# A change to a kernel

A Trainium2 kernel in raw Bass. Each change is traced through the code before it is run; then its result is given, and at the end why.

## The inputs

The reference program's inputs, by name, type and shape:

~~~text
L0_attn_x: float32 [16, 512, 128]
L0_attn_qkv_w: float32 [384, 128]
L0_attn_qkv_b: float32 [384]
L0_attn_proj_w: float32 [128, 128]
L0_attn_proj_b: float32 [128]
L0_ffn_router_w: float32 [160, 128]
L0_ffn_expert_bias: float32 [160]
L0_ffn_w_gate: float32 [160, 64, 128]
L0_ffn_w_down: float32 [160, 128, 64]
L0_ffn_w_gate_shared: float32 [64, 128]
L0_ffn_w_down_shared: float32 [128, 64]
L0_c: float32 [16, 128]
L0_wmod: float32 [128, 768]
~~~

## The kernel

This version passes the check below. Parts that the changes do not touch are left out, as marked.

~~~python
from contextlib import ExitStack
import concourse.bass as bass
import concourse.mybir as mybir
from concourse.alu_op_type import AluOpType as ALU
F32, BF16, I32, U32 = mybir.dt.float32, mybir.dt.bfloat16, mybir.dt.int32, mybir.dt.uint32
ACT = mybir.ActivationFunctionType
AX = mybir.AxisListType
P = 128
NB, S, D = 16, 512, 128
NT = S // P
H, HD = 16, 8
NE, TOPK, INTER = 160, 8, 64
GRP = 4
LATE = 14
SPAN = S * TOPK // P
NPAGE1 = NE + LATE * SPAN
NPAGE = 2 * NE + NB * SPAN
NGRP1, NGRP = NPAGE1 // GRP, NPAGE // GRP
PCOL1 = -(-LATE * SPAN // P)
PCOL = PCOL1 - (-(NB - LATE) * SPAN // P)
SLOTS = 8
MAXROW = 48
Q_RUNS = ((0, (0, 0, 0)), (3, (1, 1)), (5, (2,)))
K_RUNS = ((0, (0, 1, 2)), (3, (0, 1)), (5, (0,)))
EPS = 1e-5
SCALE = 1.0 / HD ** 0.5
NEG = -3.0e38
WROW = INTER + D
PACK = GRP * INTER + GRP * D // 2
TAKEN = float(2 ** 18)
TILES = 8
DEEP = 10
SLOT = 3
SWITCH = 28
PUTS = 64
class Events:
    def __init__(self, sem, names):
        self.sem, self.names, self.k = sem, names, 0
    def done(self, ins, name):
        assert self.names[self.k % len(self.names)] == name, (name, self.names[self.k % len(self.names)])
        self.k += 1
        ins.then_inc(self.sem, 1)
    def wait(self, eng, name, n):
        wait(eng, self.sem, n * len(self.names) + self.names.index(name) + 1)
def wait(eng, sem, value):
    if value > 0:
        eng.wait_ge(sem, value)
def merge(*streams):
    timed = []
    for order, (steps, start, end, *lag) in enumerate(streams):
        share = (end - start) / len(steps)
        for k, step in enumerate(steps):
            for j, (name, f) in enumerate(step.items()):
                at = start + share * (k + 0.5 + j * (lag[0] if lag else 0.9) / max(len(step) - 1, 1))
                timed.append((at, order, k, j, {name: f}))
    return [t[-1] for t in sorted(timed, key=lambda t: t[:4])]
def run(eng_name, eng, steps):
    for step in steps:
        if eng_name in step:
            step[eng_name](eng)
def build(nc, x, wts, brow, wexp, wpack, wds, const, constb, restb, out):
    with ExitStack() as ctx:
        def sb(name, shape, dt=F32):
            return ctx.enter_context(nc.sbuf_tensor(name, shape, dt))
        def sem(name):
            return ctx.enter_context(nc.semaphore(name))
        qd = nc.dram_tensor("q_stacks", (NB, 2, 64, 8 * S), BF16, kind="Internal").ap()
        kd = nc.dram_tensor("k_stacks", (NB, 2, 64, 8 * S), BF16, kind="Internal").ap()
        pages = nc.dram_tensor("pages", (NPAGE * P, D), F32, kind="Internal").ap()
        results = nc.dram_tensor("results", (NPAGE * P, D), F32, kind="Internal").ap()
        eb_d = nc.dram_tensor("eb_parts", (1, 3 * NE), BF16, kind="Internal").ap()
        ends_d = nc.dram_tensor("page_ends", (1, NB * NE), F32, kind="Internal").ap()
        table_d = nc.dram_tensor("page_table", (PCOL * P,), I32, kind="Internal").ap()
        nw = wts.shape[1]
        w_all = sb("w_all", [P, nw])
        col = {}
        at = 0
        for name, width in (("wq", D), ("wqr", D), ("wk", D), ("wkr", D), ("wv", D), ("wp", D), ("rw", NE),
                            ("wmod", 6 * D), ("cT", NB), ("wgs", INTER), ("bq", 1), ("bqr", 1), ("bk", 1),
                            ("bkr", 1), ("bp", 1), ("bv", 1)):
            col[name] = w_all[:, at:at + width]
            at += width
        assert at == nw
        eb_row = sb("eb_row", [1, NE])
        eb_part = sb("eb_part", [3, NE], BF16)
        wds_sb = sb("wds_sb", [P, D])
        c_all = sb("c_all", [P, const.shape[1]])
        cosT, sinT = c_all[:, 0:S], c_all[:, S:2 * S]
        ident = c_all[:, 2 * S:2 * S + P]
        iota_e = c_all[:, 2 * S + P:2 * S + P + NE]
        page_no = c_all[:, 2 * S + P + NE:2 * S + P + NE + PCOL]
        cb_all = sb("cb_all", [P, 10 * P], BF16)
        identb, upper, onesb, pick_lo, pick_hi, late = (cb_all[:, i * P:(i + 1) * P] for i in range(6))
        mask_w = cb_all[:, 6 * P:10 * P]
        shelf = sb("shelf", [P, 10, S], BF16)
        part = {"q": shelf[:, 0:3, :], "k": shelf[:, 3:6, :]}
        masked, rest_rows = shelf[:, 6:8, :], shelf[:, 8:10, :]
        work = sb("work", [P, 6, S])
        ones_row = sb("ones_row", [1, P])
        zero_row = sb("zero_row", [1, NE])
        mhalf = sb("mhalf", [P, NT])
        silu_c = sb("silu_c", [P, NB])
        sig_c = sb("sig_c", [P, NB])
        mod = sb("mod", [P, 6, NB])
        gsign = sb("gsign", [P, 2, NB])
        gabs = sb("gabs", [P, 2, NB])
        gneg = sb("gneg", [P, 2, NB])
        ga_bp = sb("ga_bp", [P, NB])
        bpv = sb("bpv", [P, 1])
        xr = sb("xr", [P, NB * NT, D])
        vh = sb("vh", [P, NB, S])
        qm = sb("qm", [P, 2, 2, S], BF16)
        km = sb("km", [P, 2, 2, S], BF16)
        qe = sb("qe", [P, 2, 2, S], BF16)
        ke = sb("ke", [P, 2, 2, S], BF16)
        prob = sb("prob", [P, 20, S])
        v_ext = sb("v_ext", [P, NT, H, 32])
        stat = sb("stat", [P, NT, 6])
        mv = sb("mv", [P, NT, 2])
        var = sb("var", [P, NT])
        rstd = sb("rstd", [P, NT])
        xn = work[:, 0, :].rearrange("p (t d) -> p t d", d=D)
        hT, rest, full, rot_a, rot_b = (work[:, k, :] for k in range(1, 6))
        rmax = sb("rmax", [P, 2, 8, NT])
        rmax_rest = sb("rmax_rest", [P, 64])
        rmax_part = sb("rmax_part", [P, 3, 64], BF16)
        rmax_T = sb("rmax_T", [64, 3 * P], BF16)
        oT = sb("oT", [P, 2, S])
        rden = sb("rden", [P, NT, 4])
        onorm = sb("onorm", [P, NT, D])
        on_att = sb("on_att", [P, 2, S])
        onT, att = on_att[:, 0, :], on_att[:, 1, :]
        stat2 = sb("stat2", [P, NT, 6])
        mv2 = sb("mv2", [P, NT, 2])
        var2 = sb("var2", [P, NT])
        rstd2 = sb("rstd2", [P, NT])
        xn2 = sb("xn2", [P, NT, D])
        h2T = sb("h2T", [P, S])
        h2 = sb("h2", [P, NT, D])
        logit = sb("logit", [P, NT, NE])
        free_rows = sb("free_rows", [P, GRP, D])
        logit_cut = on_att[:, :, :].rearrange("p a t -> p (a t)")[:, 0:NT * NE].rearrange("p (t k) -> p t k", k=NE)
        chosen = sb("chosen", [P, NT, NE], BF16)
        v8 = sb("v8", [P, NT, TOPK])
        i8 = sb("i8", [P, NT, TOPK], U32)
        j8 = sb("j8", [P, NT, TOPK], U32)
        hit = sb("hit", [P, NT, TOPK, TOPK])
        pos8 = sb("pos8", [P, NT, TOPK])
        sg = sb("sg", [P, NT, TOPK])
        sg_sum = sb("sg_sum", [P, NT])
        pos_s = sb("pos_s", [P, NT * TOPK], U32)
        pos_all = sb("pos_all", [P, NB, NT * TOPK], U32)
        wts_all = sb("wts_all", [P, NB, NT * TOPK])
        step_p = sb("step_p", [P, 2, NE])
        place = xn2[:, :, :].rearrange("p t d -> p (t d)")[:, 0:2 * NE].rearrange("p (t k) -> p t k", k=NE)
        junk = on_att[:, :, :].rearrange("p a t -> p (a t)").bitcast(BF16)[:, 0:TOPK * NE] \
            .rearrange("p (k e) -> p k e", k=TOPK)
        page_bc = sb("page_bc", [P, 2, NE])
        rows = sb("rows", [1, 2, 2, NE])
        filled = sb("filled", [1, NE], BF16)
        fill = sb("fill", [1, NE])
        total = sb("total", [1, NE])
        newp_i = sb("newp_i", [1, NE], I32)
        newp = sb("newp", [1, NE])
        endp = sb("endp", [1, 2, NE])
        curd = sb("curd", [1, NE])
        bank = [ctx.enter_context(nc.psum_tensor(f"bank{i}", [P, 512], F32)) for i in range(8)]
        MX, ST, PV, MA, MB = bank[0:2], bank[2:5], bank[5], bank[6], bank[7]
        s_w, s_const, s_x, s_zero, s_set, s_zfill, s_rest = (
            sem(n) for n in ("s_w", "s_const", "s_x", "s_zero", "s_set", "s_zfill", "s_rest"))
        s_modd, s_modp, s_moda = sem("s_modd"), sem("s_modp"), sem("s_moda")
        s_eb, s_ebd = sem("s_eb"), sem("s_ebd")
        pre_d = Events(sem("pre_d"), ["stats", "aggr", "var", "xn", "q_a", "q_b", "q", "k_a", "k_b", "k"])
        pre_g = Events(sem("pre_g"), ["rstd", "q_rest", "q_3", "k_rest", "k_3"])
        pre_a = Events(sem("pre_a"), ["hT", "q_1", "q_2", "k_1", "v", "k_2"])
        pre_p = Events(sem("pre_p"), ["T", "q_a", "q_b", "k_a", "k_b", "v"])
        s_store = {"q": sem("s_store_q"), "k": sem("s_store_k")}
        s_mxp, s_mxd = sem("s_mxp"), sem("s_mxd")
        fin_d = Events(sem("fin_d"), ["m1", "rest", "m2", "m3"])
        s_finp, s_fina, s_mstore = sem("s_finp"), sem("s_fina"), sem("s_mstore")
        s_ldm = [sem(f"s_ldm{c}") for c in range(4)]
        s_lde = [sem(f"s_lde{c}") for c in range(4)]
        s_exp, s_exa = sem("s_exp"), sem("s_exa")
        s_pv, s_ov, s_ot, s_rd, s_on, s_vx = (sem(n) for n in ("s_pv", "s_ov", "s_ot", "s_rd", "s_on", "s_vx"))
        post_p = Events(sem("post_p"), ["onT", "proj", "attT", "h2T", "log0", "log1", "cnt", "bc", "z0", "z1", "h2"])
        post_a = Events(sem("post_a"), ["onT", "att", "h2T", "h2T_keep", "log0", "log1", "sig", "bc", "h2"])
        post_d = Events(sem("post_d"), ["x1", "stats", "aggr", "var", "xn", "v8", "i8", "cut", "chosen",
                                        "w1", "w2", "w3", "w4", "w5", "total", "newp_i", "newp", "endp", "curd0", "jump", "filled", "fill",
                                        "curd1", "curd2", "open",
                                        "step0", "zs0", "place0", "pos0", "at0", "step1", "zs1", "place1", "pos1", "at1",
                                        "pos_s", "pos_all", "wts", "same"])
        post_g = Events(sem("post_g"), ["rstd", "hit", "four", "two", "wts"])
        s_scat = sem("s_scat")
        s_ends = sem("s_ends")
        s_tab, s_tabd, s_pos = [sem("s_tab1"), sem("s_tab2")], [sem("s_tabd1"), sem("s_tabd2")], sem("s_pos")
        s_new = sem("s_new")
        SETDONE = 7
        eb_all = logit[0:1, 0:2, :].rearrange("p t k -> p (t k)").bitcast(BF16)[:, 0:3 * NE]
        eb_cut = [eb_all[:, k * NE:(k + 1) * NE] for k in range(3)]
        eb_left = logit[0:1, 2, :]
        def plain_rows(e, n):
            for w, d in enumerate((qd, kd)):
                e.dma_start(d[bass.ds(n, 1), :, MAXROW:64].rearrange("o a r (g t) -> (r g) (o a) t", t=S),
                            rest_rows[:, w:w + 1, :].broadcast_to([P, 2, S])).then_inc(s_rest, 16)
        setup = [
            {"sp": lambda e: [
                e.dma_start(xr[:, 0:NT, :], x[0].rearrange("(t p) d -> p t d", p=P)).then_inc(s_x, 16),
                e.dma_start(w_all[:, :], wts).then_inc(s_w, 16),
                e.dma_start(c_all[:, :], const).then_inc(s_const, 16),
                e.dma_start(cb_all[:, :], constb).then_inc(s_const, 16),
                e.dma_start(eb_row[:, :], brow).then_inc(s_const, 16),
                e.dma_start(wds_sb[:, :], wds).then_inc(s_const, 16),
                e.dma_start(rest_rows[:, :, :].rearrange("p w t -> p (w t)"), restb).then_inc(s_const, 16),
                e.wait_ge(s_set, SETDONE - 1),
                [clear(e, z) for z in range(ZSET)],
                e.wait_ge(s_const, 80),
                plain_rows(e, 0),
                e.wait_ge(s_x, 16),
                e.dma_start(xr[:, NT:2 * NT, :], x[1].rearrange("(t p) d -> p t d", p=P)).then_inc(s_x, 16)]},
            {"pool": lambda e: [
                e.memset(v_ext[:, :, :, :], 0.0).then_inc(s_zero, 1),
                e.wait_ge(s_zero, 1),
                e.memset(v_ext[:, :, :, HD:HD + 1], 1.0).then_inc(s_zero, 1)],
             "dve": lambda e: [
                e.memset(mhalf[:, :], -0.5).then_inc(s_set, 1),
                e.memset(ones_row[:, :], 1.0).then_inc(s_set, 1),
                e.memset(zero_row[:, :], 0.0).then_inc(s_set, 1),
                e.memset(fill[:, :], 0.0).then_inc(s_set, 1),
                e.memset(endp[:, 1, :], float(NE)).then_inc(s_set, 1),
                e.memset(free_rows[:, :, :], 0.0).then_inc(s_set, 1)]},
            {"act": lambda e: [e.wait_ge(s_w, 16),
                               e.activation(sig_c[:, :], col["cT"], ACT.Exp, scale=-1.0).then_inc(s_moda, 1)]},
            {"dve": lambda e: [e.wait_ge(s_moda, 1),
                               e.tensor_scalar(sig_c[:, :], sig_c[:, :], 1.0, None, ALU.add).then_inc(s_modd, 1),
                               e.wait_ge(s_modd, 1),
# ... lines 236 to 274 left out
        MODDONE = 11
        def xtile(n, t):
            return xr[:, bass.ds(n * NT + t, 1), :].rearrange("p o d -> p (o d)")
        def seq(n):
            return xr[:, bass.ds(n * NT, NT), :]
        def mcol(j, n):
            return mod[:, j, bass.ds(n, 1)]
        def x_loads(first, last):
            return [{"sp": lambda e: e.dma_start(
                xr[:, first * NT:last * NT, :].rearrange("p (n t) d -> p n t d", t=NT),
                x[first:last].rearrange("n (t p) d -> p n t d", p=P)).then_inc(s_x, 16)}]
        ZG = 4
        ZN = SPAN // GRP // ZG
# ... lines 288 to 290 left out
        def second(n):
            return Z2 * min(n, LATE) // LATE
        def zeros(n):
            return Z0 + ZN * n + second(n) if n < LATE else Z1 + Z2
        def clear(e, z):
            dst = pages[bass.ds(z * (ZG * GRP * P), ZG * GRP * P), :].rearrange("(b p r) c -> p b (r c)", b=ZG, p=P)
            src = free_rows[:, :, :].rearrange("p (o r) c -> p o (r c)", o=1).broadcast_to([P, ZG, GRP * D])
            e.dma_start(dst, src).then_inc(s_zfill, 16)
        X_DONE = {0: 16, 1: 32, 2: 48, 4: 64, 9: 80}
        ZSET = 5
        def first_clears():
            return [{"sp": lambda e, z=z: clear(e, z)} for z in range(Z0)]
        def clears(n):
            own = range(Z0 + ZN * (n - 1), Z0 + ZN * n) if n < LATE else range(0)
            return [{"sp": lambda e, z=z: clear(e, z)}
                    for z in [*own, *range(Z1 + second(n - 1), Z1 + second(n))]]
# ... lines 307 to 321 left out
            def rs(e):
                pre_d.wait(e, "var", n)
                if n == 0:
                    e.wait_ge(s_set, 1)
                pre_g.done(e.tensor_tensor(rstd[:, :], var[:, :], mhalf[:, :], ALU.pow), "rstd")
# ... lines 327 to 346 left out
            def modulate(e):
                pre_p.wait(e, "T", n)
                if n == 0:
                    e.wait_ge(s_modd, MODDONE)
                pre_a.done(e.activation(hT[:, :], MA[:, :], ACT.Identity, bias=mcol(0, n), scale=mcol(1, n)), "hT")
# ... lines 352 to 355 left out
                def proj_a(e, w=w, prev=prev):
                    if prev is None:
                        pre_a.wait(e, "hT", n)
                    else:
                        pre_d.wait(e, prev + "_b", n)
                    pre_p.done(e.matmul(MA[:, :], col["w" + w], hT[:, :], start=True, stop=True), w + "_a")
                def rope_a(e, w=w):
                    pre_p.wait(e, w + "_a", n)
                    if w == "k":
                        pre_d.wait(e, "q", n)
                    pre_d.done(e.scalar_tensor_tensor(out=rot_a[:, :], in0=MA[:, :], scalar=col["b" + w], in1=cosT,
                                                      op0=ALU.add, op1=ALU.mult), w + "_a")
                def proj_b(e, w=w):
                    pre_d.wait(e, w + "_a", n)
                    pre_p.done(e.matmul(MA[:, :], col["w" + w + "r"], hT[:, :], start=True, stop=True), w + "_b")
                def rope_b(e, w=w):
                    pre_p.wait(e, w + "_b", n)
                    pre_d.done(e.scalar_tensor_tensor(out=rot_b[:, :], in0=MA[:, :], scalar=col["b" + w + "r"],
                                                      in1=sinT, op0=ALU.add, op1=ALU.mult), w + "_b")
                def turned(e, w=w):
                    pre_d.wait(e, w + "_b", n)
                    pre_g.wait(e, "k_rest" if w == "q" else "q_rest", n - 1 if w == "q" else n)
                    pre_d.done(e.tensor_tensor(full[:, :], rot_a[:, :], rot_b[:, :], ALU.add), w)
                def part1(e, w=w):
                    pre_d.wait(e, w, n)
                    wait(e, s_store[w], 16 * 6 * n)
                    pre_a.done(e.activation(part[w][:, 0, :], full[:, :], ACT.Identity), w + "_1")
                def rest1(e, w=w):
                    pre_a.wait(e, w + "_1", n)
                    pre_g.wait(e, "k_3" if w == "q" else "q_3", n - 1 if w == "q" else n)
                    pre_g.done(e.tensor_tensor(rest[:, :], full[:, :], part[w][:, 0, :], ALU.subtract),
                               w + "_rest")
                def part2(e, w=w):
                    pre_g.wait(e, w + "_rest", n)
                    pre_a.done(e.activation(part[w][:, 1, :], rest[:, :], ACT.Identity), w + "_2")
                def part3(e, w=w):
                    pre_a.wait(e, w + "_2", n)
                    pre_g.done(e.tensor_tensor(part[w][:, 2, :], rest[:, :], part[w][:, 1, :], ALU.subtract),
                               w + "_3")
# ... lines 395 to 409 left out
            def v_proj(e):
                pre_d.wait(e, "k_b", n)
                for t in range(NT):
                    last = e.matmul(MA[:, t * P:(t + 1) * P], hT[:, t * P:(t + 1) * P], col["wv"],
                                    start=True, stop=True)
                pre_p.done(last, "v")
            def v_keep(e):
                pre_p.wait(e, "v", n)
                pre_a.done(e.activation(vh[:, bass.ds(n, 1), :].rearrange("p o t -> p (o t)"), MA[:, :],
                                        ACT.Identity), "v")
# ... lines 420 to 422 left out
        UNITS = 10
        def unit_half(u, pieces):
            if u >= 8:
                return [(0,) + pieces[2][0], (1,) + pieces[2][1]]
            return [(u // 4,) + p for p in pieces[u % 4 // 2]]
        MAX_PIECES = (((3, 0),), ((2, 0), (0, 3 * P)), ((1, 0), (1, 2 * P)))
        EXP_PIECES = (((0, 0),), ((1, 0), (3, 3 * P)), ((2, 0), (2, 2 * P)))
# ... lines 430 to 444 left out
            def begin(e):
                if u == 0:
                    e.wait_ge(s_ldm[c], 32 * (n + 1))
                wait(e, s_mxd, n * 4 * UNITS + g - 1)
            def product(e, k):
                h, i, c0 = pieces[k]
                last = e.matmul(MX[g % 2][:, c0:c0 + (i + 1) * P], qm[rows_, c % 2, h, i * P:(i + 1) * P],
                                km[rows_, c % 2, h, 0:(i + 1) * P], start=True, stop=True, skip_group_check=True)
                if k == len(pieces) - 1:
                    last.then_inc(s_mxp, 1)
# ... lines 455 to 480 left out
            def turn(e):
                fin_d.wait(e, "m3", n)
                pre_a.wait(e, "v", min(n + 1, NB - 1))
                for j in range(3):
                    last = e.transpose(ma_b[0:64, j * P:(j + 1) * P], rmax_part[:, j, :], identb)
                last.then_inc(s_finp, 1)
            def keep(e):
                e.wait_ge(s_finp, n + 1)
                wait(e, s_mstore, 32 * n)
                e.activation(rmax_T[:, :], ma_b[0:64, 0:3 * P], ACT.Identity).then_inc(s_fina, 1)
            def store(e):
                wait(e, s_fina, n + 1)
                for par in range(2):
                    dst = qd[bass.ds(n, 1), par].rearrange("o r t -> (o r) t")[MAXROW:MAXROW + 3, :]
                    e.dma_start(dst.rearrange("r (g t) -> g r t", t=P),
                                rmax_T[32 * par:32 * par + 32, :].rearrange("g (r t) -> g r t", t=P)) \
                     .then_inc(s_mstore, 16)
            return split, turn, keep, store
        def stack(d, n, c):
            return d[bass.ds(n, 1)].rearrange("o a r t -> (o a r) t")[:, 2 * c * S:(2 * c + 2) * S]
        def exp_place(h, par, j):
            if j == 2:
                return 8 + par, 2 * P * h
            return (0 if j == 0 else 4) + 2 * h + par, 3 * P if j == 3 else 0
        def exp_loads(n, quads):
            def load(e, c):
                wait(e, s_mstore, 32 * (n + 1))
                wait(e, s_exp, n * 4 * UNITS + (c - 1) * UNITS)
                e.dma_start(qe[:, c % 2, :, :].rearrange("p h t -> p (h t)"), stack(qd, n, c)).then_inc(s_lde[c], 16)
                e.dma_start(ke[:, c % 2, :, :].rearrange("p h t -> p (h t)"), stack(kd, n, c)).then_inc(s_lde[c], 16)
            return [{"sp": lambda e, c=c: load(e, c)} for c in quads]
# ... lines 512 to 517 left out
            def begin(e):
                if u == 0:
                    e.wait_ge(s_lde[c], 32 * (n + 1))
                wait(e, s_exa, n * 4 * UNITS + g - prev + 1)
            def product(e, k):
                h, j, c0 = pieces[k]
                e.matmul(ST[g % 3][:, c0:c0 + S - j * P], ke[rows_, c % 2, h, j * P:(j + 1) * P],
                         qe[rows_, c % 2, h, j * P:S], start=(k == 0), stop=True, skip_group_check=True)
# ... lines 526 to 534 left out
            def step(e, k):
                if k < len(pieces):
                    product(e, k)
                elif k == len(pieces):
                    hide(e, pick_lo, 0)
                else:
                    hide(e, pick_hi, P // 2).then_inc(s_exp, 1)
            def expo(e):
                e.wait_ge(s_exp, n * 4 * UNITS + g + 1)
                if u == 0:
                    wait(e, s_pv, 4 * n + c - 1)
                slot = (c % 2) * UNITS + exp_place(pieces[0][0], par, pieces[0][1])[0]
                e.activation(prob[:, slot, :], ST[g % 3][:, :], ACT.Exp, scale=SCALE).then_inc(s_exa, 1)
# ... lines 548 to 580 left out
            def take(e):
                e.wait_ge(s_pv, 4 * n + c + 1)
                wait(e, s_ot, 4 * n + c - 1)
                e.activation(oT[:, c % 2, :], PV[:, :], ACT.Identity).then_inc(s_ov, 1)
            def turn(e):
                e.wait_ge(s_ov, 4 * n + c + 1)
                for t in range(NT):
                    last = e.transpose(PV[:, t * P:(t + 1) * P], oT[:, c % 2, t * P:(t + 1) * P], ident)
                last.then_inc(s_ot, 1)
# ... lines 590 to 603 left out
        LAG = 0
        def core(i):
            nm = i + 1 if 0 <= i + 1 < NB else None
            steps = []
            todo_m = list(range(4 * UNITS)) if nm is not None else []
            todo_e = [(q, u) for q in range(4 * i - 1, 4 * i + 3) if 0 <= q < 4 * NB for u in range(UNITS)]
            alone = max(len(todo_m) - len(todo_e), 0)
            split = max_end(nm)[0] if nm is not None else None
            while todo_m or todo_e:
                gm, ge = [], []
                if todo_m:
                    gm, todo_m = todo_m[:2], todo_m[2:]
                if todo_e and 4 * UNITS - len(todo_m) > alone:
                    ge, todo_e = todo_e[:2], todo_e[2:]
                behind = [attend(q - 1)[u - LAG:u - LAG + 2] if u >= LAG else []
                          for q, u in ge[:1] if q > 0]
                behind = behind[0] if behind else []
                if gm:
                    units = [max_unit(nm, g) for g in gm]
                    steps.append({"pe": pair(*units), "dve": lambda e, us=units: [u[3](e) for u in us]})
                    for g in gm:
                        if g in (UNITS + 1, 2 * UNITS + 1):
                            steps.extend(max_loads(nm, [g // UNITS + 1]))
                    if not todo_m:
                        steps.append({"dve": split})
                steps += behind[0:1]
                if ge:
                    units = [exp_unit(q // 4, q % 4 * UNITS + u) for q, u in ge]
                    steps.append({"pe": pair(*units), "act": lambda e, us=units: [u[3](e) for u in us]})
                steps += behind[1:2]
            if i == NB:
                steps += attend(4 * NB - 1)
            return steps
# ... lines 637 to 645 left out
        def ends_store(e, n):
            post_d.wait(e, "endp", n)
            e.dma_start(ends_d[:, bass.ds(n * NE, NE)], endp[:, n % 2, :]).then_inc(s_ends, 16)
        def over_rank(a):
            return a[:, :, :].rearrange("p t (k o) -> p t k o", o=1).broadcast_to([P, NT, TOPK, TOPK])
        def over_place(a):
            return a[:, :, :].rearrange("p t (o k) -> p t o k", o=1).broadcast_to([P, NT, TOPK, TOPK])
        def post(n):
            steps = []
            P_, A_, D_, G_ = post_p, post_a, post_d, post_g
            def on_turn(e):
                e.wait_ge(s_on, 4 * (n + 1))
                A_.wait(e, "h2", n - 1)
                for t in range(NT):
                    last = e.transpose(MB[:, t * P:(t + 1) * P], onorm[:, t, :], ident)
                P_.done(last, "onT")
            def on_keep(e):
                P_.wait(e, "onT", n)
                D_.wait(e, "at1", n - 1)
                A_.done(e.activation(onT, MB[:, :], ACT.Identity), "onT")
            steps.append({"pe": on_turn, "act": on_keep})
            def proj(e):
                A_.wait(e, "onT", n)
                P_.done(e.matmul(MB[:, :], col["wp"], onT, start=True, stop=True), "proj")
            def gate(e):
                P_.wait(e, "proj", n)
                A_.done(e.activation(att, MB[:, :], ACT.Identity, bias=ga_bp[:, bass.ds(n, 1)],
                                     scale=mcol(2, n)), "att")
            steps.append({"pe": proj, "act": gate})
            def att_turn(e):
                A_.wait(e, "att", n)
                for t in range(NT):
                    last = e.transpose(MB[:, t * P:(t + 1) * P], att[:, t * P:(t + 1) * P], ident)
                P_.done(last, "attT")
            def residual(e):
                P_.wait(e, "attT", n)
                D_.done(e.tensor_tensor(seq(n), seq(n), MB[:, :].rearrange("p (t d) -> p t d", d=D), ALU.add), "x1")
# ... lines 683 to 693 left out
            def rs(e):
                D_.wait(e, "var", n)
                G_.done(e.tensor_tensor(rstd2[:, :], var2[:, :], mhalf[:, :], ALU.pow), "rstd")
# ... lines 697 to 705 left out
            def turn(e):
                D_.wait(e, "xn", n)
                for t in range(NT):
                    last = e.transpose(MB[:, t * P:(t + 1) * P], xn2[:, t, :], ident)
                P_.done(last, "h2T")
            def modulate(e):
                P_.wait(e, "h2T", n)
                A_.done(e.activation(h2T[:, :], MB[:, :], ACT.Identity, bias=mcol(3, n), scale=mcol(4, n)), "h2T")
                wait(e, s_vx, 4 * (n + 1))
                A_.done(e.activation(vh[:, bass.ds(n, 1), :].rearrange("p o t -> p (o t)"), MB[:, :],
                                     ACT.Identity, bias=mcol(3, n), scale=mcol(4, n)), "h2T_keep")
# ... lines 717 to 737 left out
            def top(e, half):
                if half == 0:
                    A_.wait(e, "log1", n)
                for t in (2 * half, 2 * half + 1):
                    last = e.max(v8[:, t, :], logit[:, t, :])
                if half == 1:
                    D_.done(last, "v8")
            def top_at(e, half):
                if half == 0:
                    D_.wait(e, "v8", n)
                for t in (2 * half, 2 * half + 1):
                    last = e.max_index(i8[:, t, :], v8[:, t, :], logit[:, t, :])
                if half == 1:
                    D_.done(last, "i8")
            def cut(e, half):
                if half == 0:
                    D_.wait(e, "v8", n)
                for t in (2 * half, 2 * half + 1):
                    last = e.match_replace(logit_cut[:, t, :], v8[:, t, :], logit[:, t, :], NEG)
                if half == 1:
                    D_.done(last, "cut")
            def choose(e):
                D_.wait(e, "cut", n)
                P_.wait(e, "z1", n - 1)
                D_.done(e.tensor_scalar(chosen[:, :, :], logit_cut[:, :, :], NEG, None, ALU.is_equal), "chosen")
            def count(e):
                D_.wait(e, "chosen", n)
                for t in range(NT):
                    last = e.matmul(MB[0:1, 0:NE], onesb[:, 0:1], chosen[:, t, :], start=(t == 0), stop=(t == NT - 1))
                P_.done(last, "cnt")
# ... lines 768 to 770 left out
            def sig(e):
                D_.wait(e, "v8", n)
                G_.wait(e, "hit", n - 1)
                A_.done(e.activation(sg[:, :, :], v8[:, :, :], ACT.Exp, scale=-1.0), "sig")
# ... lines 775 to 828 left out
            def spread(e):
                D_.wait(e, "filled", n)
                P_.done(e.matmul(MB[:, 0:2 * NE], ones_row[:, :], rows[:, now, :, :].rearrange("p a k -> p (a k)"),
                                 start=True, stop=True), "bc")
            def spread_keep(e):
                P_.wait(e, "bc", n)
                D_.wait(e, "place1", n - 1)
                A_.done(e.activation(page_bc[:, :, :].rearrange("p a k -> p (a k)"), MB[:, 0:2 * NE],
                                     ACT.Identity), "bc")
# ... lines 838 to 866 left out
                def pick(e, half=half):
                    D_.wait(e, f"place{half}", n)
                    for k in range(2):
                        last = e.max(pos8[:, 2 * half + k, :], place[:, k, :])
                    D_.done(last, f"pos{half}")
                steps.append({"pe": rank, "dve": where})
                def pick_at(e, half=half):
                    D_.wait(e, f"pos{half}", n)
                    for k in range(2):
                        last = e.max_index(j8[:, 2 * half + k, :], pos8[:, 2 * half + k, :], place[:, k, :])
                    D_.done(last, f"at{half}")
                steps.append({"dve": pick})
                steps.append({"dve": pick_at})
            def back(e):
                D_.wait(e, "zs1", n)
                for t in range(NT):
                    last = e.transpose(MB[:, t * P:(t + 1) * P], h2T[:, t * P:(t + 1) * P], ident)
                P_.done(last, "h2")
            def back_keep(e):
                P_.wait(e, "h2", n)
                wait(e, s_scat, 16 * NT * TOPK * n)
                A_.done(e.activation(h2[:, :, :], MB[:, :].rearrange("p (t d) -> p t d", d=D), ACT.Identity), "h2")
# ... lines 889 to 915 left out
        def scatters(n):
            return [{"pool": lambda e, t=t, k=k: scatter(e, n, t, k)} for t in range(NT) for k in range(TOPK)]
        def paced(steps, i, start, end):
            def step(e, f, at):
                pairs, part = divmod(int(4 * UNITS * at) - 2, 2)
                if pairs >= 0 and (part == 1 or i + 1 >= NB):
                    wait(e, s_exp, 4 * UNITS * i - UNITS + 2 * (pairs + 1))
                elif pairs >= 0:
                    e.wait_ge(s_mxp, 4 * UNITS * (i + 1) + 2 * (pairs + 1))
                f(e)
            share = (end - start) / len(steps)
            return [{"pool": lambda e, f=st["pool"], at=start + share * (k + 0.5): step(e, f, at)}
                    for k, st in enumerate(steps)], start, end
        s_gbd, s_gbp, s_gba = (sem(n) for n in ("s_gbd", "s_gbp", "s_gba"))
        s_shu, s_sha, s_shw, s_shd, s_shx = (sem(n) for n in ("s_shu", "s_sha", "s_shw", "s_shd", "s_shx"))
# ... lines 931 to 934 left out
        def gb(n):
            return gb_half[n // 8][:, n % 8, :]
# ... lines 937 to 946 left out
            def mm(e):
                if q == 0:
                    e.wait_ge(s_fina, NB)
                else:
                    e.wait_ge(s_gba, q)
                e.wait_ge(s_gbd, q + 2)
                e.matmul(MA[:, :], ones_sq, hT[:, :], start=True, stop=True).then_inc(s_gbp, 1)
# ... lines 954 to 963 left out
        SH_UP, SH_DOWN = bank[5], [bank[6], bank[5]]
        def shared():
            up_steps, down_steps = [], []
            for m in range(NB // 2):
                b = m % 2
                def up(e, m=m, b=b):
                    if m == 0:
                        e.wait_ge(s_on, 4 * NB)
                        e.wait_ge(s_gba, 4)
                        e.wait_ge(s_tabd[0], TABDONE[0])
                    post_a.wait(e, "h2T_keep", 2 * m + 1)
                    wait(e, s_shx, 2 * m)
                    for half in range(2):
                        last = e.matmul(SH_UP[64 * half:64 * half + 64, :], col["wgs"], vh[:, 2 * m + half, :],
                                        start=True, stop=True)
                    last.then_inc(s_shu, 1)
                def act(e, m=m, b=b):
                    e.wait_ge(s_shu, m + 1)
                    wait(e, s_shd, m - 1)
                    e.activation(hs[b][:, :], SH_UP[:, :], ACT.Silu).then_inc(s_sha, 1)
                def scale(e, m=m, b=b):
                    if m == 0:
                        e.wait_ge(s_gba, 4)
                        e.wait_ge(s_tabd[0], TABDONE[0])
                    wait(e, s_shd, m - 1)
                    for half in range(2):
                        rows_ = slice(64 * half, 64 * half + 64)
                        last = e.tensor_tensor(wds_g[b][rows_, :], wds_sb[rows_, :], gb(2 * m + half)[rows_, :], ALU.mult)
                    last.then_inc(s_shw, 1)
                def down(e, m=m, b=b):
                    e.wait_ge(s_sha, m + 1)
                    e.wait_ge(s_shw, m + 1)
                    for t in range(NT):
                        for half in range(2):
                            rows_ = slice(64 * half, 64 * half + 64)
                            last = e.matmul(SH_DOWN[half][:, t * D:(t + 1) * D], hs[b][rows_, t * P:(t + 1) * P],
                                            wds_g[b][rows_, :], start=True, stop=True)
                    last.then_inc(s_shd, 1)
                def add(e, m=m, b=b):
                    e.wait_ge(s_shd, m + 1)
                    for half in range(2):
                        e.tensor_tensor(seq(2 * m + half), seq(2 * m + half),
                                        SH_DOWN[half][:, :].rearrange("p (t d) -> p t d", d=D), ALU.add) \
                         .then_inc(s_shx, 1)
                up_steps.append({"pe": up, "act": act, "dve": scale})
                down_steps.append({"pe": down, "dve": add})
            return [st for m in range(NB // 2) for st in (up_steps[m], down_steps[m])]
        HALF, SHARE, AHEAD1 = 17, 18, 8
        def turn_a(i):
# ... lines 1013 to 1058 left out
        HALFD = DEEP // 2
        BASE = [UNITS * S * h for h in range(2)]
# ... lines 1061 to 1074 left out
        LAST = NB - 1
        SETS = ((0, LATE, 0, PCOL1), (LATE, NB, PCOL1, PCOL))
        TABDONE = [2 * (last - first) + 2 for _, _, first, last in SETS]
# ... lines 1078 to 1117 left out
            def store(e):
                e.wait_ge(done, TABDONE[k])
                e.dma_start(table_d[c0 * P:c1 * P].rearrange("(c p) -> p c", p=P), table_i[:, c0:c1],
                            allow_slow_non_contiguous=True).then_inc(s_tab[k], 16)
            return [{"sp": load}] + [{"dve": lambda e, c=c: count(e, c)} for c in range(c0, c1)] \
                + [{"dve": expert, "sp": store}]
        def table_in(e, k):
            n0, n1, c0, _ = SETS[k]
            e.wait_ge(s_tab[k], 32)
            e.dma_start(tab[:, n0 * SPAN:n1 * SPAN], table_d[c0 * P:c0 * P + (n1 - n0) * SPAN].rearrange("(o c) -> o c", o=1)) \
             .then_inc(s_tab[k], 16)
        TX, GT, YP = bank[0:2], bank[2], bank[3:5]
        NSTEP, FIRST, SPREAD = NGRP // 2, 15, 16
        def b_rows(d, m):
            return d[bass.ds(m * 2 * GRP * P, 2 * GRP * P), :].rearrange("(g p q) d -> p g (q d)", g=2, q=GRP)
        def entry(G):
            if G < NE // GRP or NGRP1 <= G < NGRP1 + NE // GRP:
                return None
            return G * GRP - NE if G < NGRP1 else G * GRP - 2 * NE
        def w_gate(G, j):
            return w_in[G % DEEP][:, j, 0:INTER] if entry(G) is not None else \
                w_flat[G % DEEP][:, j * INTER:(j + 1) * INTER]
        def w_down(G, j):
            half = slice(64 * (j % 2), 64 * (j % 2) + 64)
            at = GRP * INTER + (j // 2) * D
            return w_in[G % DEEP][half, j, INTER:WROW] if entry(G) is not None else w_flat[G % DEEP][half, at:at + D]
        def weights_in(G):
            return 16 * sum(1 if entry(g) is None else GRP for g in range(G % DEEP, G + 1, DEEP))
# ... lines 1146 to 1158 left out
                if at is None:
                    first = (G if G < NGRP1 else G - NGRP1) * P
                    e.dma_start(w_flat[G % DEEP][:, 0:PACK], wpack[first:first + P, :]).then_inc(s_wl[G % DEEP], 16)
                else:
                    for j in range(GRP):
                        e.dma_start(w_in[G % DEEP][:, j, :], wexp[bass.ds(wrow[g * GRP + j], P), :]) \
                         .then_inc(s_wl[G % DEEP], 16)
                if g % 2 == 1 and m + 1 >= 4:
                    rows_in(e, m + 1)
        def rows_in(e, m):
            if m >= NSTEP:
                return
            wait(e, s_T, m - SLOT + 1)
            if m == 2:
                e.wait_ge(s_tabd[0], TABDONE[0])
            if 2 * m == NGRP1:
                e.wait_ge(s_scat, 16 * NT * TOPK * NB)
            e.dma_start(x_two[m % SLOT].rearrange("p (g c) -> p g c", g=2), b_rows(pages, m)).then_inc(s_xl[m % SLOT], 16)
        def y_store(e, m):
            e.wait_ge(s_YD, m + 1)
            e.wait_ge(s_YA, m + 1)
            e.dma_start(b_rows(results, m), y_sb[:, m % 2, :, :].rearrange("p (g j) d -> p g (j d)", g=2)) \
             .then_inc(s_ys[m % 2], 16)
        def b_step(m):
            def tr(e):
                e.wait_ge(s_xl[m % SLOT], 16 * (m // SLOT + 1))
                if m == 0:
                    e.wait_ge(s_mxd, NB * 4 * UNITS)
                wait(e, s_XD, m)
                wait(e, s_XA, m)
                for two in range(2):
                    for q in range(GRP):
                        last = e.transpose(TX[two][:, :].rearrange("d (p q) -> d q p", q=GRP)[:, q, :],
                                           x_two[m % SLOT][:, (two * GRP + q) * D:(two * GRP + q + 1) * D], ident)
                last.then_inc(s_T, 1)
            def xt(e, two, s_mine):
                e.wait_ge(s_T, m + 1)
                wait(e, s_G, m - 1)
                if m == 1:
                    e.wait_ge(s_tabd[0], TABDONE[0])
                dst = x_T[m % 2][:, two * GRP * P:(two + 1) * GRP * P]
                if two == 0 and m < SWITCH:
                    e.tensor_copy(dst, TX[two][:, :]).then_inc(s_mine, 1)
                else:
                    wait(e, s_mine, m)
                    e.activation(dst, TX[two][:, :], ACT.Identity).then_inc(s_mine, 1)
            def gate(e, m=m - 1):
                e.wait_ge(s_XD, m + 1)
                e.wait_ge(s_XA, m + 1)
                wait(e, s_H, m)
                for two in range(2):
                    G = 2 * m + two
                    e.wait_ge(s_wl[G % DEEP], weights_in(G))
                    for j in range(GRP):
                        half, at = 64 * (j % 2), two * GRP // 2 + j // 2
                        last = e.matmul(GT[half:half + 64, at * P:(at + 1) * P], w_gate(G, j),
                                        x_T[m % 2][:, (two * GRP + j) * P:(two * GRP + j + 1) * P],
                                        start=True, stop=True)
                last.then_inc(s_G, 1)
            def silu(e, m=m - 1):
                e.wait_ge(s_G, m + 1)
                wait(e, s_Y, m)
                e.activation(h_g, GT[:, :], ACT.Silu).then_inc(s_H, 1)
            def down(e, m=m - 2):
                e.wait_ge(s_H, m + 1)
                wait(e, s_YD, m)
                wait(e, s_YA, m)
                for two in range(2):
                    for j in range(GRP):
                        half, at = 64 * (j % 2), two * GRP // 2 + j // 2
                        last = e.matmul(YP[j % 2][:, at * D:(at + 1) * D], h_g[half:half + 64, at * P:(at + 1) * P],
                                        w_down(2 * m + two, j), start=True, stop=True)
                last.then_inc(s_Y, 1)
            def y_out(e, par, s_mine, m=m - 2):
                e.wait_ge(s_Y, m + 1)
                wait(e, s_ys[m % 2], 16 * (m // 2))
                dst = y_sb[:, m % 2, par::2, :]
                src = YP[par][:, :].rearrange("p (j d) -> p j d", d=D)
                if par == 0 and m < SWITCH:
                    e.tensor_copy(dst, src).then_inc(s_mine, 1)
                else:
                    wait(e, s_mine, m)
                    e.activation(dst, src, ACT.Identity).then_inc(s_mine, 1)
            steps = []
            if m < NSTEP:
                even, odd = (lambda e: xt(e, 0, s_XD)), (lambda e: xt(e, 1, s_XA))
                steps.append({"pe": tr, "dve": even, "act": odd} if m < SWITCH else
                             {"pe": tr, "act": lambda e: [even(e), odd(e)]})
            if 0 <= m - 2 < NSTEP:
                even_y, odd_y = (lambda e: y_out(e, 0, s_YD)), (lambda e: y_out(e, 1, s_YA))
                steps.append({"pe": down, "dve": even_y, "act": odd_y} if m - 2 < SWITCH else
                             {"pe": down, "act": lambda e: [even_y(e), odd_y(e)]})
            if 0 <= m - 1 < NSTEP:
                steps.append({"pe": gate, "act": silu})
            if 0 <= m - 2 < NSTEP:
                steps.append({"act": lambda e: y_store(e, m - 2)})
            return steps
        s_gt = [sem(f"s_gt{i}") for i in range(TILES)]
        s_o = [sem(f"s_o{i}") for i in range(TILES)]
        sum_d = Events(sem("sum_d"), ["mul", "sum", "gate", "fin"])
        def gathers(e, n):
            ready = (NE // GRP if n < LATE else 2 * NE // GRP) // 4 + SPAN // GRP // 4 * (n + 1)
            if n == 0:
                e.wait_ge(s_pos, 5)
            for r in range(2):
                e.wait_ge(s_ys[r], 16 * ready)
            for t in range(NT):
                i, T = (n * NT + t) % TILES, n * NT + t
                if T < TILES:
                    e.wait_ge(s_shu, T + 1)
                sum_d.wait(e, "sum", T - TILES)
                for k in range(TOPK):
                    if k % 2 == 0:
                        e.wait_ge(s_Y, min(NGRP, NE // GRP + (T * TOPK + k) // 3) // 2)
                    e.indirect_dma_start(
                        out=y8[:, i, k, :], out_offset=None, in_=results[0:ready * 4 * GRP * P, :],
                        in_offset=bass.IndirectOffsetOnAxis(ap=pos_all[:, n, t * TOPK + k:t * TOPK + k + 1], axis=0),
                    ).then_inc(s_gt[i], 16)
        def combine(e, T):
            n, t, i = T // NT, T % NT, T % TILES
            weights = wts_all[:, bass.ds(n, 1), t * TOPK:(t + 1) * TOPK].rearrange("p o (k c) -> p (o k) c", c=1)
            e.wait_ge(s_gt[i], 16 * TOPK * (T // TILES + 1))
            sum_d.done(e.tensor_tensor(y8[:, i, :, :], y8[:, i, :, :], weights.broadcast_to([P, TOPK, D]), ALU.mult), "mul")
            sum_d.wait(e, "mul", T)
            wait(e, s_o[i], 16 * (T // TILES))
            sum_d.done(e.tensor_reduce(o_sb[:, i, :], y8[:, i, :, :].rearrange("p k d -> p d k"), AX.X, ALU.add), "sum")
            sum_d.wait(e, "sum", T)
            sum_d.done(e.tensor_tensor(o_sb[:, i, :], o_sb[:, i, :], gb(n), ALU.mult), "gate")
            sum_d.wait(e, "gate", T)
            sum_d.done(e.tensor_tensor(o_sb[:, i, :], o_sb[:, i, :], xtile(n, t), ALU.add), "fin")
        def put(e, T):
            sum_d.wait(e, "fin", T)
            n, t, i = T // NT, T % NT, T % TILES
            e.dma_start(out[bass.ds(n, 1), t * P:(t + 1) * P, :].rearrange("o p d -> p (o d)"), o_sb[:, i, :]) \
             .then_inc(s_o[i], 16)
        def spread_rows(e):
            t = [buf.rearrange("p (n k) -> p n k", k=NT * TOPK).bitcast(I32)
                 for buf in (work[:, 0, :], work[:, 1, :], work[:, 2, :])]
            p_ = pos_all[:, :, :].bitcast(I32)
            e.wait_ge(s_gbp, 4)
            e.tensor_scalar(t[0], p_, 9, 9, ALU.logical_shift_right, ALU.logical_shift_left).then_inc(s_pos, 1)
            e.tensor_scalar(t[1], p_, 127, 2, ALU.bitwise_and, ALU.logical_shift_left).then_inc(s_pos, 1)
            e.tensor_scalar(t[2], p_, 7, 3, ALU.logical_shift_right, ALU.bitwise_and).then_inc(s_pos, 1)
            e.wait_ge(s_pos, 3)
            e.tensor_tensor(t[0], t[0], t[1], ALU.add).then_inc(s_pos, 1)
            e.wait_ge(s_pos, 4)
            e.tensor_tensor(p_, t[0], t[2], ALU.add).then_inc(s_pos, 1)
        def experts(e, name):
            if name == "sp":
                for h in range(2):
                    e.wait_ge(s_pv, 4 * NB - 1 + h)
                    if h == 0:
                        e.wait_ge(s_scat, 16 * NT * TOPK * LATE)
                    rows_in(e, h)
                    b_load(e, h)
                rows_in(e, 2)
                rows_in(e, 3)
                table_in(e, 0)
                stored = 0
                for k in range(2, NGRP // 4):
                    if k == 6:
                        run(name, e, table(1)[:1])
                    if k == NE // GRP // 4:
                        e.wait_ge(s_tab[0], 48)
                    if k == 20:
                        run(name, e, table(1)[1:])
                        table_in(e, 1)
                        e.wait_ge(s_tab[1], 48)
                    b_load(e, k)
                    while PUTS + 13 * stored // 4 < 4 * (k + 1) and stored < NB * NT:
                        put(e, stored)
                        stored += 1
                for T in range(stored, NB * NT):
                    put(e, T)
                for i in range(TILES):
                    e.wait_ge(s_o[i], 16 * NB * NT // TILES)
            if name == "pool":
                for n in range(NB):
                    gathers(e, n)
            if name in ("pe", "dve", "act"):
                for m in range(FIRST, NSTEP + 2):
                    run(name, e, b_step(m))
                    if m in shared_at:
                        run(name, e, shared_at[m])
                    if m == SPREAD and name == "dve":
                        post_g.wait(e, "wts", LAST)
                        spread_rows(e)
                    if m == SWITCH + 2:
                        run(name, e, table(1) if name == "dve" else [])
            if name == "dve":
                for T in range(NB * NT):
                    combine(e, T)
        def beside(steps, first):
            def step(e, f, steps_done):
                wait(e, s_T, steps_done)
                f(e)
            return [{"pool": lambda e, f=st["pool"], g=(first + 13 * k // len(steps)) // 2: step(e, f, g)}
                    for k, st in enumerate(steps)]
        shared_at = {}
        for k, st in enumerate(shared()):
            shared_at.setdefault(SPREAD + 1 + 7 * k // 8, []).append(st)
        def tail():
            return merge((core(NB), 0.0, 0.15, 0.95), (post(NB - 2)[HALF:], 0.0, 0.22, 0.6), (scatters(NB - 3)[SHARE:], 0.0, 0.2),
                         (post(NB - 1), 0.25, 0.7, 0.6), (beside(scatters(NB - 2), 0), 0.24, 0.62),
                         (beside(scatters(NB - 1), 15), 0.71, 1.0),
                         ([st for m in range(FIRST) for st in b_step(m)], 0.13, 1.0, 0.0))
        def program(name):
            def f(e):
                norm, turned = ({k: f for k, f in pre(0)[2].items() if (k == "dve") == first} for first in (True, False))
                run(name, e, setup[:2] + pre(0)[:1] + setup[2:4] + [pre(0)[1], norm] + setup[4:6] + [turned] + setup[6:])
                for i in range(-2, NB):
                    run(name, e, turn_a(i))
                run(name, e, tail())
                experts(e, name)
            return f
        block = ctx.enter_context(nc.Block())
        block.sync(program("sp"))
        block.gpsimd(program("pool"))
        block.tensor(program("pe"))
        block.vector(program("dve"))
        block.scalar(program("act"))
def kernel(L0_attn_x, L0_attn_qkv_w, L0_attn_qkv_b, L0_attn_proj_w, L0_attn_proj_b, L0_ffn_router_w,
           L0_ffn_expert_bias, L0_ffn_w_gate, L0_ffn_w_down, L0_ffn_w_gate_shared, L0_ffn_w_down_shared,
           L0_c, L0_wmod):
    import ml_dtypes
    import numpy as np
    import concourse.bacc as bacc
    from concourse.bass_utils import run_bass_kernel_spmd
    a = lambda v: np.asarray(v)
    qkv_w, qkv_b = a(L0_attn_qkv_w), a(L0_attn_qkv_b)
    h2, par, d = np.arange(8), np.arange(2), np.arange(HD)
    order = ((2 * h2[None, None, :] + par[:, None, None]) * HD + d[None, :, None]).reshape(-1)
    turned = ((2 * h2[None, None, :] + par[:, None, None]) * HD + ((d + HD // 2) % HD)[None, :, None]).reshape(-1)
    wq, wk, wv = qkv_w[0:D], qkv_w[D:2 * D], qkv_w[2 * D:3 * D]
    bq, bk, bv = qkv_b[0:D], qkv_b[D:2 * D], qkv_b[2 * D:3 * D]
    wts = np.concatenate([
        wq[order].T, wq[turned].T, wk[order].T, wk[turned].T, wv.T, a(L0_attn_proj_w).T, a(L0_ffn_router_w).T,
        a(L0_wmod), a(L0_c).T, a(L0_ffn_w_gate_shared).T, bq[order][:, None], bq[turned][:, None],
        bk[order][:, None], bk[turned][:, None], a(L0_attn_proj_b)[:, None], bv[:, None]], axis=1)
    wg, wd = a(L0_ffn_w_gate).transpose(0, 2, 1), a(L0_ffn_w_down).transpose(0, 2, 1)
    wexp = np.concatenate([wg, np.concatenate([wd, wd], axis=1)], axis=2).reshape(NE * P, WROW)
    gates = wg.reshape(NE // GRP, GRP, P, INTER).transpose(0, 2, 1, 3).reshape(NE * P // GRP, GRP * INTER)
    downs = wd.reshape(NE // GRP, GRP // 2, P, D).transpose(0, 2, 1, 3).reshape(NE * P // GRP, GRP * D // 2)
    wpack = np.concatenate([gates, downs], axis=1)
    freqs = (1.0 / 10000.0 ** (np.arange(HD // 2, dtype=np.float32) / np.float32(HD // 2))).astype(np.float32)
    angle = np.arange(S, dtype=np.float32)[:, None] * freqs[None, :]
    dd = order % HD
    cos = np.cos(angle).astype(np.float32).T[dd % (HD // 2)]
    sin = np.sin(angle).astype(np.float32).T[dd % (HD // 2)] * np.where(dd < HD // 2, -1.0, 1.0)[:, None]
    column = np.arange(PCOL)
    page_no = np.where(column < PCOL1, NE + column * P, NPAGE1 + NE + (column - PCOL1) * P)[None, :] + np.arange(P)[:, None]
    const = np.concatenate([cos, sin, np.eye(P), np.tile(np.arange(NE), (P, 1)), page_no], axis=1).astype(np.float32)
    r, c = np.arange(P)[:, None], np.arange(P)[None, :]
    pick_lo = np.tile(np.eye(P // 2, P), (2, 1))
    late = np.where(np.arange(P // 2)[:, None] > np.arange(P)[None, :], -1e9, 0.0)
    cut = P // 2 + P * np.arange(NT)
    at = np.arange(S)
    q_rest, k_rest = np.zeros((64 - MAXROW, S)), np.ones((64 - MAXROW, S))
    q_rest[3:3 + NT] = np.where(at[None, :] < cut[:, None], -1e9, 0.0)
    k_rest[3:3 + NT] = at[None, :] >= cut[:, None]
    restb = np.concatenate([np.repeat(q_rest, 8, axis=0), np.repeat(k_rest, 8, axis=0)], axis=1).astype(ml_dtypes.bfloat16)
    constb = np.concatenate([np.eye(P), (r < c) + TAKEN * (r == c), np.ones((P, P)), pick_lo, np.roll(pick_lo, P // 2, axis=1), np.tile(late, (2, 1)),
                             np.zeros((P, S - P)),
                             np.where(c > r, -1e9, 0.0)], axis=1).astype(ml_dtypes.bfloat16)
    arrays = {"x": a(L0_attn_x), "wts": wts, "brow": a(L0_ffn_expert_bias)[None, :],
              "wexp": wexp, "wpack": wpack, "wds": np.concatenate([a(L0_ffn_w_down_shared).T] * 2, axis=0), "const": const, "constb": constb, "restb": restb}
    arrays = {k: np.ascontiguousarray(v) for k, v in arrays.items()}
    nc = bacc.Bacc("TRN2", target_bir_lowering=False, num_devices=1)
    ins = [nc.dram_tensor(k, v.shape, mybir.dt.from_np(v.dtype), kind="ExternalInput").ap()
           for k, v in arrays.items()]
    out = nc.dram_tensor("out", (NB, S, D), F32, kind="ExternalOutput").ap()
    build(nc, *ins, out)
    return run_bass_kernel_spmd(nc, [arrays], core_ids=[0]).results[0]["out"]
~~~

## The check

Each version is built for the chip and then run in the instruction-level simulator with its race detector on. The run must end, and the outputs must be finite and agree with the reference within bounds. A version can fail by a data race, a semaphore race, a deadlock, NaN or inf, wrong values, a read of memory that it has not written, or a refusal by the build. The simulator fills memory that was never written with NaN and refuses most reads of bytes that still belong to an earlier tile. The race detector takes semaphore waits and drains, with what follows from them, as order. Queue order serves between TensorE's matmuls and transposes, except in the row-tile case below; on another engine it does not order a compute instruction's write after an earlier compute instruction's read, whatever the distance. It also counts as data races, when nothing orders them, two engines on one PSUM bank and 32-partition quadrant, reads included; two matmuls from different row tiles of one tiling mode into one bank and quadrant; and two Pool instructions in which different Q7 cores both read or both write the same 16 partitions, the cores being counted from each operand's start partition. A wait on an engine's compute instruction covers its earlier compute instructions. Most reads of SBUF or PSUM bytes last written under another tensor's name are refused, padding included.

## Change 1, to the kernel above

~~~diff
--- before.py
+++ after.py
@@ -32,7 +32,7 @@
 DEEP = 10
 SLOT = 3
 SWITCH = 28
-PUTS = 64
+PUTS = 76
 class Events:
     def __init__(self, sem, names):
         self.sem, self.names, self.k = sem, names, 0
@@ -1356,7 +1356,7 @@
                     for k, st in enumerate(steps)]
         shared_at = {}
         for k, st in enumerate(shared()):
-            shared_at.setdefault(SPREAD + 1 + 7 * k // 8, []).append(st)
+            shared_at.setdefault(SPREAD + 6 + 7 * k // 8, []).append(st)
         def tail():
             return merge((core(NB), 0.0, 0.15, 0.95), (post(NB - 2)[HALF:], 0.0, 0.22, 0.6), (scatters(NB - 3)[SHARE:], 0.0, 0.2),
                          (post(NB - 1), 0.25, 0.7, 0.6), (beside(scatters(NB - 2), 0), 0.24, 0.62),
~~~

### Trace

1. Hunks in order.
 - `PUTS` 64 to 76: alters only `while PUTS + 13 * stored // 4 < 4 * (k + 1)` on SP, hence where `put` (which waits `sum_d` "fin" and increments `s_o[i]`) stands among the `b_load` calls.
 - `SPREAD + 1` to `SPREAD + 6` in `shared_at`: moves the 16 shared steps on PE, ACT and DVE. It touches banks 5 and 6, `hs`, `wds_g`, `vh`, `xr` and `s_shu`, `s_sha`, `s_shw`, `s_shd`, `s_shx`. No operand, shape or address changes.

2. Constants: SPAN = 32, NPAGE1 = 608, NPAGE = 832, NGRP1 = 152, NGRP = 208, NSTEP = 104. With `7 * k // 8` running 0 to 13, the shared steps move from m = 17..30 to m = 22..35. The loop `range(FIRST, NSTEP + 2)` covers 15..105, so all 16 are still issued once, in the same order: up0 and down0 at 22, up7 at 34, down7 at 35.

3. Does SP now block on a put that needs work SP has not loaded? At k = 18, 76 < 76 is false. At k = 19 the limit is 80: stored 0 gives 76 and stored 1 gives 79, so puts 0 and 1 follow `b_load(e, 19)`; stored 2 gives 82. `put(0)` needs `combine(0)`, which DVE reaches only after its loop, hence after add 7 at m = 35. By then groups 0..79 are loaded. `b_step(35)` needs rows 35 and gate weights for groups 68 and 69, all issued by k = 17. Formerly the first put stood at k = 16 with groups to 67 loaded and step 30 needed. The margin survives.

4. Gathers for n = 0 wait `s_ys` at 16 * 12 for both r, so steps 0..23, whose stores ACT issues through `b_step(25)`; that is far below group 79. `s_Y` for T = 0 and 1 is at most (40 + 5) // 2 = 22. Middle trip n = 7, T = 28: 60 steps, last store in `b_step(61)`, so groups to 123; `put(28)` stands where 4(k + 1) > 167. Last interleaved: at k = 51, 76 + 13s // 4 < 208 allows s up to 40, so 41 puts. T = 40 needs 68 steps and is reached with all 208 groups loaded. The rest go out in `for T in range(stored, NB * NT)`, and each `s_o[i]` still reaches 128. Later puts hold back DVE and Pool through `s_o` and "sum". From m = 28 the expert steps use ACT in place of DVE, so on groups already loaded they advance without combine.

5. Could a gather overwrite `vh` before the later `up` reads it? The declaration of `y8` is left out; its 32 KiB of tiles match `vh`. Regardless, `if T < TILES: e.wait_ge(s_shu, T + 1)` holds tile T behind `up` m = T, which reads sequences 2T and 2T + 1. Tile 7 waits for 8, produced at m = 34. Moving `up` later moves the gather with it.

6. PSUM: shared work writes banks 5 and 6; expert steps use `bank[0:2]`, `bank[2]` and `bank[3:5]`. Bank 5 serves both `SH_UP` and `SH_DOWN[1]`: `up` waits `s_shx` 2m, so the preceding adds are complete, and `down` waits `s_sha`. The new neighbours after SWITCH = 28, ACT's even `xt` and `y_out`, stay in banks 0 and 3, with `wait(e, s_mine, m)` across the change of engine.

7. DVE order changes once: `table(1)` at m = 30 used to follow every shared step and now precedes those at 31..35. Does it wait for SP at k = 20? SP's load is at k = 6; `store` waits `TABDONE[1]` = 4, which `count` and `expert` provide, and put 0 comes after `table(1)` in DVE order. No printed cycle exists. The bodies of `count` and `expert` are left out, so their scratch and any wait on `s_shd` or `s_shx` are unknown. The waits on `s_tabd[0]` in `up` and `scale` concern set 0.

8. Final add 7, then combine, touch the same `xr` on DVE. The Trainium skill says the drain alone does not make a same-engine read-after-write safe. Here `sum_d.wait(e, "gate", T)` stands before "fin", and a wait on that later DVE instruction covers add 7.

9. `spread_rows` stays at m = 16, ahead of all shared steps as before, with `s_pos` unchanged.

10. Both moves keep their distance: the first put moves three k, or six steps, against five for the shared work. The riskiest new ordering is `table(1)` amid shared steps; its hidden scratch remains the residual risk. The riskiest printed access, the gather over `vh`, is closed by `e.wait_ge(s_shu, T + 1)`. No printed fault appears; the forecast is that the version passes.

Verdict before the run: it passes the check (chance of passing: 75 in 100).

### Result

The version passed the check. It also gave the right result on a Trainium2 chip.

## Why change 1 passed

A near version deadlocked:

~~~text
DeadlockException: Deadlock detected!
simulate(): machine quiescent with 17 timeline(s) still parked — deadlock:
  core 0 I-18767: parked on SemWait { wait: SyncWait { sync_type: semaphore, id: 172, ant_name: Some("s_xl2"), wait_mode: sem_ge_imm, wait_value: Some(192), wait_reg: None }, receive_overhead_ns: 12 }
  core 0 I-2050: parked on SemWait { wait: SyncWait { sync_type: semaphore, id: 199, ant_name: Some("sum_d"), wait_mode: sem_ge_imm, wait_value: Some(4), wait_reg: None }, receive_overhead_ns: 0 }
[cut]
~~~

From that version to this one:

~~~diff
--- before.py
+++ after.py
@@ -33,5 +33,5 @@
 SLOT = 3
 SWITCH = 28
-PUTS = 64
+PUTS = 76
 class Events:
     def __init__(self, sem, names):
~~~

SP runs `b_load` and `put` on one queue, so a `put` that waits too early also stops the loads. `put(0)` waits for "fin" at `sum_d` 4. That comes from `combine(0)`, which DVE reaches only after the last shared add, now at m = 35. PE issues that step's `down` after `b_step(35)`, whose `tr` waits for the rows of step 35.

With `PUTS = 64`, `while PUTS + 13 * stored // 4 < 4 * (k + 1)` is first true at k = 16 (64 < 68). Taking four groups per k, groups 0..67 are then loaded and `rows_in(e, m + 1)` has reached row step 34. The message fits: `s_xl2` at 192 is 16 * (35 // 3 + 1) with 35 % 3 = 2, so `tr` at m = 35, and `sum_d` at 4 is `put(0)`. SP waits for `put(0)` and PE for rows that SP would load at k = 17. The loads stop one row step short.

With `PUTS = 76` the first put comes at k = 19 (76 < 80), with rows to step 40. The old pair, 64 with the last shared step at m = 30, was safe because 34 exceeds 30. The deciding rule comes from the code: an SP wait holds everything behind it.

The trace in hindsight. Step 3 decided it: it put the first put at k = 19 and the need of step 35 at k = 17. It did not try 64 with the moved steps, which would have shown a shortfall of one row step.

False in step 4: "60 steps" and "`b_step(61)`" for n = 7. `ready` is 10 + 2 * 8 = 26, so 52 steps, last stored in `b_step(53)`; the `s_Y` wait for T = 28 reaches 58. "T = 40 needs 68 steps": `ready` gives 64 and `s_Y` 74. "(40 + 5)" is a loose bound, not an error: the wait stands only at even k, which gives 40 + 4, and 22 holds.

False in step 7: "DVE order changes once"; the shared scales and adds also move behind later `b_step` copies.

The hidden `count` and `expert` scratch, left open in step 7, raised no fault in the run.

To carry over. When consumer work on one queue is moved later, find the last input it needs and check that the queue issuing that input does not first wait on the consumer's result; here the put threshold had to move with the shared steps.
